# Four-layer vision network with selective scan, convolution, linear attention and spectral mixing

A Trainium2 kernel in Tile, and a series of changes to it. Each change is traced through the code, then its result is given.

`layer0` runs a selective scan over 8 halves (batch and orientation) of 24 phases each. A phase handles 8 channels by 16 states on 128 partitions in 4 chunks of 1024 columns, scanned forward and then backward on the vector engine, with the decay factors exponentiated by the scalar engine into PSUM. Preparation of the next batch, the transposed copies and the output projection of the previous batch are generators in `aside`, which `piece` advances step by step between the scan instructions; they pass data through DRAM tiles such as `delta_s`, `du_s`, `bc_s` and `y_s`. Dependencies on tiles are recorded in the order in which the code issues accesses, so a load waits only for writes issued before it. `layers123` then applies a convolution, attention, two feed-forward blocks in 8-bit floats and a Fourier-domain block, batch by batch.

## The inputs

The reference program's inputs, by name, type and shape:

~~~text
x: float32 [4, 64, 64, 96]
L0_conv_W_in: float32 [384, 96]
L0_conv_conv_w: float32 [192, 192, 3, 3]
L0_conv_conv_b: float32 [192]
L0_conv_x_proj_w: float32 [38, 192]
L0_conv_dt_proj_w: float32 [192, 6]
L0_conv_dt_proj_b: float32 [192]
L0_conv_A_logs: float32 [192, 16]
L0_conv_Ds: float32 [192]
L0_conv_W_out: float32 [96, 192]
L1_conv_dw_kernel: float32 [3, 3, 1, 96]
L1_conv_dw_bias: float32 [96]
L1_conv_pw_kernel: float32 [1, 1, 96, 96]
L1_conv_pw_bias: float32 [96]
L1_conv_gamma: float32 [96]
L1_conv_beta: float32 [96]
L1_conv_moving_mean: float32 [96]
L1_conv_moving_var: float32 [96]
L2_attn_Wqkv: float32 [96, 288]
L2_attn_bqkv: float32 [288]
L2_attn_Wff: float32 [96, 96]
L2_attn_bff: float32 [96]
L2_ffn_W1: float32 [384, 96]
L2_ffn_b1: float32 [384]
L2_ffn_W2: float32 [96, 384]
L2_ffn_b2: float32 [96]
L3_attn_w1: float32 [192, 96]
L3_attn_bn1_gamma: float32 [192]
L3_attn_bn1_beta: float32 [192]
L3_attn_bn1_mean: float32 [192]
L3_attn_bn1_var: float32 [192]
L3_attn_r: float32 [192, 192]
L3_attn_i: float32 [192, 192]
L3_attn_rb: float32 [192]
L3_attn_ib: float32 [192]
L3_attn_w2: float32 [96, 192]
L3_attn_bn2_gamma: float32 [96]
L3_attn_bn2_beta: float32 [96]
L3_attn_bn2_mean: float32 [96]
L3_attn_bn2_var: float32 [96]
L3_ffn_W1: float32 [384, 96]
L3_ffn_b1: float32 [384]
L3_ffn_W2: float32 [96, 384]
L3_ffn_b2: float32 [96]
~~~

## The kernel

This version passes the check below.

~~~python
from contextlib import ExitStack
import numpy as np
import concourse.bass as bass
import concourse.tile as tile
from concourse import mybir
from concourse._compat import with_exitstack
F32 = mybir.dt.float32
F16 = mybir.dt.float16
F8 = mybir.dt.float8e5
AF = mybir.ActivationFunctionType
ALU = mybir.AluOpType
PSUM = bass.MemoryType.PSUM
DRAM = bass.MemoryType.DRAM
NB = 4
HW = 64
L = HW * HW
C = 96
DI = 192
NS = 16
NG = DI // 8
RK = 6
BLK = 512
NBLK = L // BLK
RPB = BLK // HW
HID = 384
N1 = 64
def conv_taps():
    return [(1, 1)] + [(y, x) for y in range(3) for x in range(3) if (y, x) != (1, 1)]
def tap_window(ky, kx, r0):
    dy, dx = ky - 1, kx - 1
    ra, rb = max(0, -dy - r0), min(RPB, HW - dy - r0)
    ca, cb = max(0, -dx), min(HW, HW - dx)
    return dy, dx, ra, rb, ca, cb
CH = 1024
NCH = L // CH
@with_exitstack
def layer0(ctx: ExitStack, tc: tile.TileContext, a: dict, x1):
    nc = tc.nc
    cp = ctx.enter_context(tc.tile_pool(name="a_const", bufs=1))
    big = ctx.enter_context(tc.tile_pool(name="a_big", bufs=1))
    wk = ctx.enter_context(tc.tile_pool(name="a_work", bufs=1))
    dr = ctx.enter_context(tc.tile_pool(name="a_dram", bufs=1, space=DRAM))
    ps = ctx.enter_context(tc.tile_pool(name="a_psum", bufs=1, space=PSUM))
    def const(name, shape, src):
        t = cp.tile(shape, F32, tag=name, name=name)
        nc.sync.dma_start(t, src)
        return t
    gavg = const("gavg", [C, C], a["gavg"])
    w_in = const("w_in", [C, 2 * DI], a["w_inT"])
    conv_w = const("conv_w", [C, 2, 9, DI], a["convT"])
    conv_b = const("conv_b", [C, 2], a["conv_b"])
    xproj = const("xproj", [C, 2, RK + 2 * NS], a["xprojT"])
    dt_w = const("dt_w", [RK, DI], a["dt_wT"])
    dt_b = const("dt_b", [C, 2], a["dt_b"])
    w_out = const("w_out", [C, 2, C], a["w_outT"])
    red = const("red", [128, 32], a["red"])
    d4 = const("d4", [C, 2], a["ds"])
    nega = const("nega", [128, NG], a["a_logs"])
    nc.vector.tensor_scalar(d4, d4, 4.0, None, ALU.mult)
    nc.scalar.activation(nega, nega, AF.Exp)
    one = cp.tile([C, 2], F32, tag="one", name="one")
    nc.vector.memset(one[:, 0:1], 1.0)
    nc.vector.memset(one[:, 1:2], -1.0)
    nc.vector.tensor_scalar(nega, nega, -1.0, None, ALU.mult)
    def dram(name, shape):
        return [dr.tile(shape, F32, tag=f"{name}{b}", name=f"{name}{b}") for b in range(NB)]
    delta_s = [dram("delta_s", [DI, L]), dram("deltaT_s", [DI, L])]
    du_s = [dram("du_s", [DI, L]), dram("duT_s", [DI, L])]
    bc_s = [dram("bc_s", [2 * NS, L]), dram("bcT_s", [2 * NS, L])]
    y_s = [dram("y_s", [DI, L]), dram("yT_s", [DI, L])]
    y2_s = dram("y2_s", [DI, L])
    ud_s = dram("ud_s", [DI, L])
    sz_s = dram("sz_s", [DI, L])
    def k2(name, shape=(C, BLK)):
        return wk.tile(list(shape), F32, tag="k2", name=name, bufs=11)
    def k10(name):
        return wk.tile([C, RPB + 2, HW], F32, tag="k10", name=name, bufs=2)
    def pre_psum(name, rows=C, cols=BLK):
        t = ps.tile([128, BLK], F32, tag="pre", name=name, bufs=3)
        return t[:rows, :cols]
    ordered = [False]
    def natural_exp():
        ins = nc.scalar.preload_act_table_set("natural_log_exp_and_others")
        if not ordered[0]:
            tc.keep_in_program_order(ins)
    def turn(src, dst):
        n = src.shape[0]
        yield "short"
        t = wk.tile([C, L], F32, tag="turn", name="turn")
        nc.sync.dma_start(t[:n, :], src)
        for q in range(NCH):
            yield "short"
            o = wk.tile([C, CH], F32, tag="turned", name="turned", bufs=2)
            w = CH // HW
            nc.scalar.copy(
                o[:n, :].rearrange("p (w h) -> p w h", h=HW),
                t[:n, :].rearrange("p (h w) -> p w h", w=HW)[:, q * w : (q + 1) * w, :],
            )
            nc.scalar.dma_start(dst[:, q * CH : (q + 1) * CH], o[:n, :])
    def pre(b):
        x = a["xT"][:, b * L : (b + 1) * L]
        stats = wk.tile([C, NBLK, 6], F32, tag="stats", name="stats")
        for i in range(0, NBLK, 2):
            yield "short"
            for k in (i, i + 1):
                xs = k2("xs")
                nc.sync.dma_start(xs, x[:, k * BLK : (k + 1) * BLK])
                nc.vector.bn_stats(stats[:, k, :], xs)
        yield "short"
        mv = wk.tile([C, 2], F32, tag="mv", name="mv")
        nc.vector.bn_aggr(mv, stats.rearrange("p a b -> p (a b)"))
        gn = wk.tile([C, 4], F32, tag="gn", name="gn", bufs=2)
        pm = pre_psum("pm", C, 1)
        nc.tensor.matmul(pm, lhsT=gavg, rhs=mv[:, 0:1], start=True, stop=True)
        yield "short"
        nc.vector.tensor_copy(gn[:, 2:3], pm)
        nc.vector.tensor_tensor(gn[:, 3:4], mv[:, 0:1], gn[:, 2:3], ALU.subtract)
        nc.vector.tensor_tensor(gn[:, 3:4], gn[:, 3:4], gn[:, 3:4], ALU.mult)
        nc.vector.tensor_tensor(gn[:, 3:4], gn[:, 3:4], mv[:, 1:2], ALU.add)
        pv = pre_psum("pv", C, 1)
        nc.tensor.matmul(pv, lhsT=gavg, rhs=gn[:, 3:4], start=True, stop=True)
        yield "short"
        nc.vector.tensor_scalar(gn[:, 3:4], pv, 1e-5, None, ALU.add)
        yield "long"
        nc.scalar.activation(gn[:, 3:4], gn[:, 3:4], AF.Sqrt)
        natural_exp()
        yield "short"
        nc.vector.reciprocal(gn[:, 0:1], gn[:, 3:4])
        nc.vector.tensor_tensor(gn[:, 1:2], gn[:, 2:3], gn[:, 0:1], ALU.mult)
        nc.vector.tensor_scalar(gn[:, 1:2], gn[:, 1:2], -1.0, None, ALU.mult)
        def rows_of(i):
            r0 = RPB * i
            return r0, max(r0 - 1, 0), min(r0 + RPB + 1, HW)
        def load_x(i):
            _, lo, hi = rows_of(i)
            xb = k10("xb")
            nc.sync.dma_start(
                xb[:, : hi - lo, :], x[:, lo * HW : hi * HW].rearrange("p (r w) -> p r w", w=HW)
            )
            return xb
        nxt = load_x(0)
        late = []
        for i in range(NBLK):
            r0, lo, hi = rows_of(i)
            n = hi - lo
            cols = slice(i * BLK, (i + 1) * BLK)
            def store(dst, src):
                late.append((dst, src))
            def flush():
                for dst, src in late:
                    nc.sync.dma_start(dst, src)
                late.clear()
            yield "short"
            flush()
            xb = nxt
            nc.scalar.activation(
                xb[:, :n, :], xb[:, :n, :], AF.Identity, scale=gn[:, 0:1], bias=gn[:, 1:2]
            )
            if i + 1 < NBLK:
                nxt = load_x(i + 1)
            xp = wk.tile([C, 2, RPB + 2, HW], F32, tag="xp", name="xp")
            parts = ((0, 5), (5, n))
            def project(c):
                ps_ = []
                for ra, rb in parts:
                    p = pre_psum("p_xp", C, (rb - ra) * HW)
                    nc.tensor.matmul(
                        p, lhsT=w_in[:, c * C : (c + 1) * C], rhs=xb[:, ra:rb, :],
                        start=True, stop=True,
                    )
                    ps_.append(p)
                return ps_
            def projected(c, ps_):
                for (ra, rb), p in zip(parts, ps_):
                    nc.scalar.copy(xp[:, c, ra:rb, :], p.rearrange("p (r w) -> p r w", w=HW))
            p0 = project(0)
            yield "short"
            projected(0, p0)
            p1 = project(1)
            yield "short"
            projected(1, p1)
            u = wk.tile([C, 2, BLK], F32, tag="u", name="u", bufs=2)
            def conv(oc):
                p = pre_psum("p_conv")
                pr = p.rearrange("p (r w) -> p r w", w=HW)
                todo = [(t, kc) for t in conv_taps() for kc in range(2)]
                for k, ((ky, kx), kc) in enumerate(todo):
                    dy, dx, ra, rb, ca, cb = tap_window(ky, kx, r0)
                    at = r0 + dy - lo
                    nc.tensor.matmul(
                        pr[:, ra:rb, ca:cb],
                        lhsT=conv_w[:, kc, ky * 3 + kx, oc * C : (oc + 1) * C],
                        rhs=xp[:, kc, at + ra : at + rb, ca + dx : cb + dx],
                        start=(k == 0), stop=(k == len(todo) - 1),
                    )
                return p
            def gate(c):
                p = pre_psum("p_z")
                nc.tensor.matmul(
                    p, lhsT=w_in[:, DI + c * C : DI + (c + 1) * C],
                    rhs=xb[:, r0 - lo : r0 - lo + RPB, :], start=True, stop=True,
                )
                return p
            pc = [conv(0)]
            yield "short"
            pc.append(conv(1))
            yield "short"
            pz = [gate(0)]
            yield "long"
            nc.scalar.activation(u[:, 0, :], pc[0], AF.Silu, bias=conv_b[:, 0:1])
            pz.append(gate(1))
            nc.scalar.activation(u[:, 1, :], pc[1], AF.Silu, bias=conv_b[:, 1:2])
            for c in range(2):
                sz = k2("sz")
                nc.scalar.activation(sz, pz[c], AF.Silu)
                nc.scalar.dma_start(sz_s[b][c * C : (c + 1) * C, cols], sz)
            natural_exp()
            yield "short"
            for c in range(2):
                ud = k2("ud")
                nc.scalar.mul(ud, u[:, c, :], d4[:, c : c + 1])
                nc.scalar.dma_start(ud_s[b][c * C : (c + 1) * C, cols], ud)
            px = pre_psum("p_xd", RK + 2 * NS)
            for c in range(2):
                nc.tensor.matmul(
                    px, lhsT=xproj[:, c, :], rhs=u[:, c, :], start=(c == 0), stop=(c == 1)
                )
            yield "short"
            xd = k2("xd", (RK + 2 * NS, BLK))
            nc.scalar.copy(xd, px)
            nc.scalar.dma_start(bc_s[0][b][:, cols], xd[RK : RK + 2 * NS, :])
            def step(c):
                p = pre_psum("p_dt")
                nc.tensor.matmul(
                    p, lhsT=dt_w[:, c * C : (c + 1) * C], rhs=xd[:RK, :], start=True, stop=True
                )
                return p
            def exponentials(c, p):
                e, r = k2("e"), k2("r")
                nc.scalar.activation(e, p, AF.Abs, bias=dt_b[:, c : c + 1])
                nc.scalar.activation(r, p, AF.Relu, bias=dt_b[:, c : c + 1])
                nc.scalar.activation(e, e, AF.Exp, scale=-1.0)
                return e, r
            def logarithms(e):
                w, lg = k2("w"), k2("lg")
                nc.scalar.activation(w, e, AF.Identity, bias=one[:, 0:1])
                nc.scalar.activation(lg, w, AF.Ln)
                nc.scalar.activation(w, w, AF.Identity, bias=one[:, 1:2])
                return w, lg
            def sums(c, e, r, w, lg):
                rows = slice(c * C, (c + 1) * C)
                nc.gpsimd.tensor_tensor(w, w, e, ALU.subtract)
                nc.gpsimd.tensor_tensor(r, r, lg, ALU.add)
                yield "short"
                nc.gpsimd.tensor_tensor(r, r, w, ALU.subtract)
                store(delta_s[0][b][rows, cols], r)
                du = k2("du")
                nc.gpsimd.tensor_tensor(du, r, u[:, c, :], ALU.mult)
                store(du_s[0][b][rows, cols], du)
            pd = step(0)
            yield "short"
            e0, r0_ = exponentials(0, pd)
            pd = step(1)
            yield "short"
            w0, lg0 = logarithms(e0)
            yield "short"
            e1, r1 = exponentials(1, pd)
            for k in sums(0, e0, r0_, w0, lg0):
                yield k
                flush()
                w1, lg1 = logarithms(e1)
            yield "short"
            flush()
            for k in sums(1, e1, r1, w1, lg1):
                yield k
        yield "short"
        flush()
    def turns(b):
        yield from turn(bc_s[0][b], bc_s[1][b])
        for c in range(2):
            rows = slice(c * C, (c + 1) * C)
            yield from turn(delta_s[0][b][rows, :], delta_s[1][b][rows, :])
            yield from turn(du_s[0][b][rows, :], du_s[1][b][rows, :])
    def turn_back(b):
        for c in range(2):
            rows = slice(c * C, (c + 1) * C)
            yield from turn(y_s[1][b][rows, :], y2_s[b][rows, :])
    def post(b):
        def load(i, c):
            rows, cols = slice(c * C, (c + 1) * C), slice(i * BLK, (i + 1) * BLK)
            ts = []
            for name, src in (("y_in", y_s[0]), ("u_in", ud_s), ("y2_in", y2_s), ("sz_in", sz_s)):
                t = k2(name)
                nc.sync.dma_start(t, src[b][rows, cols])
                ts.append(t)
            return ts
        yield "short"
        held = load(0, 0)
        for i in range(NBLK):
            cols = slice(i * BLK, (i + 1) * BLK)
            p = pre_psum("p_out")
            for c in range(2):
                yield "short"
                y, u, y2, sz = held
                if (i, c) != (NBLK - 1, 1):
                    held = load(i + c, 1 - c)
                nc.gpsimd.tensor_tensor(y, y, u, ALU.add)
                nc.gpsimd.tensor_tensor(y, y, y2, ALU.add)
                yield "short"
                nc.gpsimd.tensor_tensor(y, y, sz, ALU.mult)
                nc.tensor.matmul(p, lhsT=w_out[:, c, :], rhs=y, start=(c == 0), stop=(c == 1))
            xr = k2("xr")
            nc.sync.dma_start(xr, a["xT"][:, b * L + i * BLK : b * L + (i + 1) * BLK])
            yield "short"
            nc.vector.tensor_tensor(xr, p, xr, ALU.add)
            nc.scalar.activation(xr, xr, AF.Relu)
            nc.scalar.dma_start(x1[b][:, cols], xr)
    def chunk(q):
        return slice(q * CH, (q + 1) * CH)
    halves = [(b, o) for b in range(NB) for o in ((0, 1) if b < NB - 1 else (1, 0))]
    phases = [(b, g, o) for b, o in halves for g in range(NG)]
    N = len(phases)
    dls, Bs, Ss, reps, pys = {}, {}, {}, {}, {}
    def load_delta(n, q):
        if n < N:
            b, g, o = phases[n]
            t = dls[n, q] = big.tile([128, CH], F32, tag="dl", name="dl", bufs=6)
            nc.sync.dma_start(
                t, delta_s[o][b][g * 8 : g * 8 + 8, chunk(q)].unsqueeze(0).broadcast_to([NS, 8, CH])
            )
    def load_du(n, q):
        if n < N:
            b, g, o = phases[n]
            t = Bs[n, q] = big.tile([128, CH], F32, tag="B", name="B", bufs=8)
            nc.sync.dma_start(
                t, du_s[o][b][g * 8 : g * 8 + 8, chunk(q)].unsqueeze(0).broadcast_to([NS, 8, CH])
            )
    def load_rep(h, k, q):
        if h < len(halves):
            b, o = halves[h]
            t = reps[h, k, q] = big.tile([128, CH], F32, tag=f"rep{k}", name=f"rep{k}", bufs=NCH)
            nc.sync.dma_start(
                t,
                bc_s[o][b][k * NS : (k + 1) * NS, chunk(q)].unsqueeze(1).broadcast_to([NS, 8, CH]),
            )
    def times_b(n, q):
        if n < N:
            nc.gpsimd.tensor_tensor(Bs[n, q], Bs[n, q], reps[n // NG, 0, q], ALU.mult)
    def times_c(n, q):
        if n >= 0:
            nc.gpsimd.tensor_tensor(Ss[n, q], Ss[n, q], reps[n // NG, 1, q], ALU.mult)
    def decay(n, q):
        if n < N:
            pa = ps.tile([128, CH], F32, tag="pa", name="pa", bufs=2)
            g = phases[n][1]
            nc.scalar.activation(pa, dls[n, q], AF.Exp, scale=nega[:, g : g + 1])
            return pa
    def reduce(n, q):
        if n < 0:
            return
        if q % 2 == 1:
            pys[n, q // 2] = ps.tile([128, BLK], F32, tag="py", name="py")
        py = pys[n, q // 2]
        for k in range(2):
            at = 32 * (2 * (q % 2) + k)
            nc.tensor.matmul(
                py[at : at + 32, :], lhsT=red, rhs=Ss[n, q][:, k * BLK : (k + 1) * BLK],
                start=True, stop=True,
            )
    def result(n, half):
        if n < 0:
            return
        b, g, o = phases[n]
        ys = wk.tile([128, BLK], F32, tag="ys", name="ys", bufs=2)
        nc.scalar.copy(ys, pys.pop((n, half)))
        for j in range(4):
            i = 4 * half + j
            nc.scalar.dma_start(
                y_s[o][b][g * 8 : g * 8 + 8, i * BLK : (i + 1) * BLK], ys[32 * j : 32 * j + 8, :]
            )
    aside = []
    first = []
    def piece(long=True):
        while aside:
            if not first:
                first.append(next(aside[0], None))
            if first[0] == "long" and not long:
                return False
            if first.pop() is not None:
                first.append(next(aside[0], None))
                return True
            aside.pop(0)
        return False
    def surroundings(h):
        b, o = halves[h]
        if h % 2 == 0:
            if h == 0:
                yield from turns(0)
            if b > 0:
                yield from turn_back(b - 1)
                yield from post(b - 1)
            if b + 1 < NB:
                yield from pre(b + 1)
                yield from turns(b + 1)
        elif b + 1 == NB:
            yield from turn_back(b)
    for _ in pre(0):
        pass
    for q in range(NCH):
        load_rep(0, 0, q)
        load_du(0, q)
        load_delta(0, q)
        times_b(0, q)
    for q in range(NCH):
        load_rep(0, 1, q)
        load_du(1, q)
    with tc.manual_schedule():
        ordered[0] = True
        pa = decay(0, 0)
        last = {}
        for n in range(N + 1):
            h = n // NG
            end = n == N
            for q in range(NCH):
                if q == 0:
                    load_du(n + 1, 3) if n > 0 else None
                if q < 2:
                    load_delta(n + 1, q)
                if n % NG == 0 and n > 0 and q > 0:
                    load_rep(h, 1, q - 1)
                later = decay(n, q + 1) if q < 3 else decay(n, 2)
                if q == 0:
                    times_c(n - 1, 0)
                times_b(n + 1, q)
                if q == 0:
                    result(n - 1, 1)
                if q < 2:
                    reduce(n - 1, 1 - q)
                if q == 2:
                    result(n - 1, 0)
                if end:
                    continue
                s = Ss[n, q] = big.tile([128, CH], F32, tag="S", name="S", bufs=6)
                nc.vector.tensor_tensor_scan(
                    s, pa, Bs[n, q], Ss[n, q - 1][:, CH - 1 : CH] if q else 0.0, ALU.mult, ALU.add
                )
                if q < 3:
                    pa = later
                last[0] = later
            if end:
                break
            if n % NG == 0 and n > 0:
                load_rep(h, 1, 3)
            if n % NG == 1:
                aside.append(surroundings(h))
            for k, q in enumerate(reversed(range(NCH))):
                if k < 2:
                    load_delta(n + 1, 2 + k)
                if k > 0:
                    load_du(n + 2, k - 1)
                if n % NG == NG - 2:
                    load_rep(h + 1, 0, k)
                if k == 1:
                    pa, later = later, decay(n, 1)
                elif k == 2:
                    pa, later = later, decay(n, 0)
                elif k == 3:
                    pa, later = later, decay(n + 1, 0)
                R = Bs[n, q]
                nc.vector.tensor_tensor_scan(
                    R[:, ::-1], pa[:, ::-1], R[:, ::-1],
                    Bs[n, q + 1][:, 0:1] if k else 0.0, ALU.mult, ALU.add,
                )
                nc.vector.tensor_tensor(Ss[n, q], Ss[n, q], R, ALU.add)
                if k > 0:
                    times_c(n, q + 1)
                if k > 1:
                    reduce(n, q + 2)
                for _ in range(2 if k == 0 else 1):
                    piece(long=k == 0)
            pa = later
        while piece():
            pass
    ordered[0] = False
    for _ in post(NB - 1):
        pass
@with_exitstack
def layers123(ctx: ExitStack, tc: tile.TileContext, a: dict, x1, out):
    nc = tc.nc
    cp = ctx.enter_context(tc.tile_pool(name="b_const", bufs=1))
    big = ctx.enter_context(tc.tile_pool(name="b_big", bufs=2))
    setup = ExitStack()
    tmp = setup.enter_context(tc.tile_pool(name="b_setup", bufs=4))
    ps = ctx.enter_context(tc.tile_pool(name="b_psum", bufs=6, space=PSUM))
    def psum(name, rows=128, cols=BLK, tag="mm", bufs=6):
        return ps.tile([128, BLK], F32, tag=tag, name=name, bufs=bufs)[:rows, :cols]
    turn = [0]
    def evacuate(dst, src, relu=False):
        turn[0] ^= 1
        if turn[0]:
            nc.scalar.activation(dst, src, AF.Relu if relu else AF.Copy)
        elif relu:
            nc.vector.tensor_scalar(dst, src, 0.0, None, ALU.max)
        else:
            nc.vector.tensor_copy(dst, src)
    def const(name, shape, src):
        t = cp.tile(shape, F32, tag=name, name=name)
        nc.sync.dma_start(t, src)
        return t
    def scratch(name, shape):
        return tmp.tile(shape, F32, tag="w_tmp", name=name)
    ident = const("ident", [128, 128], a["ident"])
    mean_w = const("mean_w", [C, C], a["mean_w"])
    head_mask = const("head_mask", [C, C], a["head_mask"])
    dft1 = const("dft1", [128, 2, N1], a["dft1"])
    idft1 = const("idft1", [128, 2, N1], a["idft1"])
    def rsqrt(t, eps):
        nc.vector.tensor_scalar(t, t, eps, None, ALU.add)
        nc.scalar.activation(t, t, AF.Sqrt)
        nc.vector.reciprocal(t, t)
    pw = const("pw", [C, C], a["pw"])
    dw = const("dw", [C, 9], a["dw"])
    l1v = const("l1v", [C, 6], a["l1v"])
    taps = cp.tile([C, 9, C], F32, tag="taps", name="taps")
    for t in range(9):
        nc.vector.tensor_scalar(taps[:, t, :], pw, dw[:, t : t + 1], None, ALU.mult)
    l1s = cp.tile([C, 2], F32, tag="l1s", name="l1s")
    nc.vector.tensor_copy(l1s[:, 0:1], l1v[:, 5:6])
    rsqrt(l1s[:, 0:1], 1e-3)
    nc.vector.tensor_tensor(l1s[:, 0:1], l1s[:, 0:1], l1v[:, 2:3], ALU.mult)
    p = psum("p_dwb", C, 1)
    nc.tensor.matmul(p, lhsT=pw, rhs=l1v[:, 0:1], start=True, stop=True)
    nc.vector.tensor_tensor(l1s[:, 1:2], p, l1v[:, 1:2], ALU.add)
    nc.vector.tensor_tensor(l1s[:, 1:2], l1s[:, 1:2], l1v[:, 4:5], ALU.subtract)
    nc.vector.tensor_tensor(l1s[:, 1:2], l1s[:, 1:2], l1s[:, 0:1], ALU.mult)
    nc.vector.tensor_tensor(l1s[:, 1:2], l1s[:, 1:2], l1v[:, 3:4], ALU.add)
    wk_a = const("wk_a", [C + 1, C], a["wk_a"])
    wv_a = const("wv_a", [C + 1, C], a["wv_a"])
    wqT = const("wqT", [C, C], a["wqT"])
    bq = const("bq", [C, 1], a["bq"])
    wff = const("wff", [C, C], a["wff"])
    bff = const("bff", [C, 1], a["bff"])
    def quantised(name, shape, src):
        t = scratch(name + "_f", shape)
        nc.sync.dma_start(t, src)
        q = cp.tile(shape, F8, tag=name, name=name)
        nc.vector.tensor_copy(q, t, saturate=False)
        return q
    def ffn_weights(n):
        w1 = quantised(f"w1_{n}", [C, HID], a[f"{n}_W1T"])
        w2 = quantised(f"w2_{n}", [128, 3, C], a[f"{n}_W2T"])
        biases = []
        for k, shape in (("b1", [128, 3]), ("b2", [C, 1])):
            q = quantised(f"{k}q_{n}", shape, a[f"{n}_{k}"])
            t = cp.tile(shape, F32, tag=f"{k}_{n}", name=f"{k}_{n}")
            nc.vector.tensor_copy(t, q)
            biases.append(t)
        return w1, w2, *biases
    ffn2 = ffn_weights("L2")
    ffn3 = ffn_weights("L3")
    w1s = cp.tile([C + 1, DI], F32, tag="w1s", name="w1s")
    bn1 = {k: scratch(f"bn1_{k}", [C + 1, DI]) for k in ("gamma", "beta", "mean", "var")}
    for k, t in bn1.items():
        nc.sync.dma_start(t, a[f"bn1_{k}"].broadcast_to([C + 1, DI]))
    nc.sync.dma_start(w1s[0:C, :], a["w1T"])
    rsqrt(bn1["var"], 1e-5)
    nc.vector.tensor_tensor(bn1["gamma"], bn1["gamma"], bn1["var"], ALU.mult)
    nc.vector.tensor_tensor(w1s[0:C, :], w1s[0:C, :], bn1["gamma"][0:C, :], ALU.mult)
    nc.vector.tensor_tensor(bn1["mean"], bn1["mean"], bn1["gamma"], ALU.mult)
    nc.vector.tensor_tensor(bn1["beta"], bn1["beta"], bn1["mean"], ALU.subtract)
    nc.vector.tensor_copy(w1s[C : C + 1, :], bn1["beta"][C : C + 1, :])
    filt = cp.tile([128, DI], F32, tag="filt", name="filt")
    nc.sync.dma_start(filt[0:N1, :], a["rd"].broadcast_to([N1, DI]))
    nc.sync.dma_start(filt[N1:128, :], a["idg"].broadcast_to([N1, DI]))
    imp = cp.tile([128, DI], F32, tag="imp", name="imp")
    nc.vector.memset(imp, 0.0)
    nc.sync.dma_start(imp[0:1, :], a["rb"])
    nc.sync.dma_start(imp[N1 : N1 + 1, :], a["ib"])
    nc.vector.tensor_scalar(imp, imp, float(N1), None, ALU.mult)
    w2a = const("w2a", [128, C], a["w2T"][0:128, :])
    w2b = const("w2b", [N1, C], a["w2T"][128:DI, :])
    bn2 = const("bn2", [C, 4], a["bn2"])
    s2 = cp.tile([C, 2], F32, tag="s2", name="s2")
    nc.vector.tensor_copy(s2[:, 0:1], bn2[:, 3:4])
    rsqrt(s2[:, 0:1], 1e-5)
    nc.vector.tensor_tensor(s2[:, 0:1], s2[:, 0:1], bn2[:, 0:1], ALU.mult)
    nc.vector.tensor_tensor(s2[:, 1:2], bn2[:, 2:3], s2[:, 0:1], ALU.mult)
    nc.vector.tensor_tensor(s2[:, 1:2], bn2[:, 1:2], s2[:, 1:2], ALU.subtract)
    setup.close()
    wk = ctx.enter_context(tc.tile_pool(name="b_work", bufs=2))
    def blk(i):
        return slice(i * BLK, (i + 1) * BLK)
    def b16(name):
        return big.tile([128, L], F32, tag="b16", name=name, bufs=2)
    def layer1(b, t):
        x = b16("x1")
        for h in range(2):
            nc.sync.dma_start(x[:C, h * L // 2 : (h + 1) * L // 2], x1[b][:, h * L // 2 : (h + 1) * L // 2])
        x3 = x[:C, :].rearrange("p (r w) -> p r w", w=HW)
        for i in range(NBLK):
            r0 = i * RPB
            p = psum("p_l1", C)
            p3 = p.rearrange("p (r w) -> p r w", w=HW)
            for k, (ky, kx) in enumerate(conv_taps()):
                dy, dx, ra, rb, ca, cb = tap_window(ky, kx, r0)
                nc.tensor.matmul(
                    p3[:, ra:rb, ca:cb], lhsT=taps[:, ky * 3 + kx, :],
                    rhs=x3[:, r0 + dy + ra : r0 + dy + rb, ca + dx : cb + dx],
                    start=(k == 0), stop=(k == 8),
                )
            nc.scalar.activation(t[:, blk(i)], p, AF.Identity, scale=l1s[:, 0:1], bias=l1s[:, 1:2])
    def layernorm(t, dst):
        xc = dst if dst.dtype == F32 else b16("xc")[:C, :]
        for h in range(2):
            half = range(h * NBLK // 2, (h + 1) * NBLK // 2)
            pv = psum("p_var", 128, 16, tag="acc", bufs=2)
            for i in half:
                pm = psum("p_mean", C)
                nc.tensor.matmul(pm, lhsT=mean_w, rhs=t[:, blk(i)], start=True, stop=True)
                nc.vector.tensor_tensor(xc[:, blk(i)], t[:, blk(i)], pm, ALU.subtract)
                sq = wk.tile([C, BLK], F32, tag="sq", name="sq")
                nc.scalar.activation(sq, xc[:, blk(i)], AF.Square)
                for j in range(4):
                    k = (i - half[0]) * 4 + j
                    nc.tensor.matmul(
                        pv[:, k : k + 1], lhsT=sq[:, j * 128 : (j + 1) * 128],
                        rhs=mean_w[:, 0:1], start=True, stop=True,
                    )
            rs = wk.tile([128, 16], F32, tag="rs", name="rs")
            nc.vector.tensor_scalar(rs, pv, 1e-5, None, ALU.add)
            nc.scalar.activation(rs, rs, AF.Sqrt)
            nc.vector.reciprocal(rs, rs)
            for i in half:
                pr = psum("p_rstd", C)
                for j in range(4):
                    k = (i - half[0]) * 4 + j
                    nc.tensor.matmul(
                        pr[:, j * 128 : (j + 1) * 128],
                        lhsT=rs[:, k : k + 1].broadcast_to([128, C]), rhs=ident,
                        start=True, stop=True,
                    )
                if dst.dtype == F32:
                    nc.vector.tensor_tensor(dst[:, blk(i)], xc[:, blk(i)], pr, ALU.mult)
                else:
                    nc.vector.tensor_tensor(
                        dst[:, blk(i)], xc[:, blk(i)], pr, ALU.mult, saturate=False
                    )
    def attention(t):
        ln = b16("ln_a")[:C, :]
        layernorm(t, ln)
        pg = psum("p_gram", C + 1, C + 1, tag="acc", bufs=2)
        for i in range(NBLK):
            pt = psum("p_tok", 128, 4 * C).rearrange("p (j c) -> p j c", c=C)
            for j in range(4):
                at = i * BLK + j * 128
                nc.tensor.transpose(pt[:, j, :], ln[:, at : at + 128], ident[:C, :C])
            lt = wk.tile([128, 4, C + 1], F32, tag="lt", name="lt")
            nc.gpsimd.memset(lt[:, :, C : C + 1], 1.0)
            evacuate(lt[:, :, 0:C], pt)
            for j in range(4):
                nc.tensor.matmul(
                    pg, lhsT=lt[:, j, :], rhs=lt[:, j, :],
                    start=(i == 0 and j == 0), stop=(i == NBLK - 1 and j == 3),
                )
        def small(name, rows, cols=C):
            return wk.tile([rows, cols], F32, tag="at", name=name, bufs=4)
        def product(name, rows, lhsT, rhs):
            p = psum("p_" + name, rows, C)
            nc.tensor.matmul(p, lhsT=lhsT, rhs=rhs, start=True, stop=True)
            return p
        gram = small("gram", C + 1, C + 1)
        nc.vector.tensor_copy(gram, pg)
        gk = small("gk", C + 1)
        nc.vector.tensor_copy(gk, product("gk", C + 1, gram, wk_a))
        vk = small("vk", C)
        nc.vector.tensor_tensor(vk, product("vk", C, wv_a, gk), head_mask, ALU.mult)
        kvw = small("kvw", C)
        nc.vector.tensor_copy(kvw, product("kvw", C, vk, wff))
        m = small("m", C)
        nc.vector.tensor_copy(m, product("m", C, wqT, kvw))
        bias = wk.tile([C, 1], F32, tag="at_bias", name="at_bias")
        pb = psum("p_bias", C, 1)
        nc.tensor.matmul(pb, lhsT=kvw, rhs=bq, start=True, stop=True)
        nc.vector.tensor_tensor(bias, pb, bff, ALU.add)
        for i in range(NBLK):
            p = psum("p_att", C)
            nc.tensor.matmul(p, lhsT=m, rhs=ln[:, blk(i)], start=True, stop=True)
            nc.vector.scalar_tensor_tensor(
                t[:, blk(i)], p, bias, t[:, blk(i)], ALU.add, ALU.add
            )
    def feed_forward(t, weights, done=None):
        w1, w2, b1, b2 = weights
        q = wk.tile([C, L], F8, tag="q8", name="q8", bufs=1)
        layernorm(t, q)
        for i in range(NBLK):
            y = wk.tile([128, 3, BLK], F16, tag="y16", name="y16")
            for j in range(3):
                p = psum("p_f1")
                nc.tensor.matmul(
                    p, lhsT=w1[:, j * 128 : (j + 1) * 128], rhs=q[:, blk(i)],
                    start=True, stop=True,
                )
                nc.scalar.copy(y[:, j, :], p)
                nc.vector.tensor_scalar(y[:, j, :], y[:, j, :], b1[:, j : j + 1], None, ALU.add)
            h = wk.tile([128, 3, BLK], F8, tag="h8", name="h8")
            nc.vector.tensor_scalar(h, y, 0.0, None, ALU.max, saturate=False)
            p = psum("p_f2", C)
            for j in range(3):
                nc.tensor.matmul(
                    p, lhsT=w2[:, j, :], rhs=h[:, j, :], start=(j == 0), stop=(j == 2)
                )
            z = wk.tile([C, BLK], F16, tag="z16", name="z16")
            nc.scalar.copy(z, p)
            nc.vector.tensor_scalar(z, z, b2, None, ALU.add)
            nc.vector.tensor_tensor(t[:, blk(i)], t[:, blk(i)], z, ALU.add)
            if done is not None:
                done(i)
    def spectral(t):
        ln = b16("ln_s")
        nc.gpsimd.memset(ln[C : C + 1, :], 1.0)
        layernorm(t, ln[:C, :])
        ln3 = ln[: C + 1, :].rearrange("p (n1 n2) -> p n1 n2", n2=N1)
        zs = []
        for hc in range(3):
            hs = slice(hc * N1, (hc + 1) * N1)
            hb = big.tile([128, N1, N1], F32, tag="hb", name="hb", bufs=2)
            for n0 in range(0, N1, 8):
                p = psum("p_h").rearrange("p (n h) -> p n h", h=N1)
                for j in range(8):
                    for half in (0, N1):
                        nc.tensor.matmul(
                            p[half : half + N1, j, :], lhsT=ln3[:, :, n0 + j], rhs=w1s[:, hs],
                            start=True, stop=True,
                        )
                nc.vector.scalar_tensor_tensor(
                    hb[:, n0 : n0 + 8, :], p, 0.0,
                    filt[:, hs].unsqueeze(1).broadcast_to([128, 8, N1]), ALU.max, ALU.mult,
                )
            nc.vector.tensor_tensor(hb[:, 0, :], hb[:, 0, :], imp[:, hs], ALU.add)
            z = big.tile([128, N1, N1], F32, tag="z", name="z", bufs=3)
            for h0 in range(0, N1, 8):
                p = psum("p_dft1").rearrange("p (h k) -> p h k", k=N1)
                for j in range(8):
                    for ri in range(2):
                        nc.tensor.matmul(
                            p[ri * N1 : (ri + 1) * N1, j, :], lhsT=hb[:, :, h0 + j],
                            rhs=dft1[:, ri, :], start=True, stop=True,
                        )
                evacuate(z[:, :, h0 : h0 + 8], p.rearrange("p h k -> p k h"))
            zs.append(z)
        os_ = [
            big.tile([128, N1, C // 2], F32, tag="hb", name=f"o{k}", bufs=2) for k in range(2)
        ]
        for k0 in range(0, N1, 4):
            if k0 % 8 == 0:
                tw = wk.tile([128, 8, 128], F32, tag="tw", name="tw")
                nc.sync.dma_start(tw, a["dft2"][:, k0 : k0 + 8, :])
            pa = psum("p_dft2a").rearrange("p (k m) -> p k m", m=128)
            pb = psum("p_dft2b", N1).rearrange("p (k m) -> p k m", m=128)
            for j in range(4):
                for hc, dst in enumerate((pa[0:N1], pa[N1:128], pb)):
                    nc.tensor.matmul(
                        dst[:, j, :], lhsT=zs[hc][:, k0 + j, :], rhs=tw[:, k0 % 8 + j, :],
                        start=True, stop=True,
                    )
            ya = wk.tile([128, 4, 128], F32, tag="ya", name="ya")
            yb = wk.tile([N1, 4, 128], F32, tag="yb", name="yb")
            evacuate(ya, pa, relu=True)
            evacuate(yb, pb, relu=True)
            po = psum("p_o", 128, 4 * C).rearrange("p (k c) -> p k c", c=C)
            for j in range(4):
                nc.tensor.matmul(po[:, j, :], lhsT=ya[:, j, :], rhs=w2a, start=True, stop=False)
                nc.tensor.matmul(po[:, j, :], lhsT=yb[:, j, :], rhs=w2b, start=False, stop=True)
            for k in range(2):
                evacuate(os_[k][:, k0 : k0 + 4, :], po[:, :, k * C // 2 : (k + 1) * C // 2])
        vs = [big.tile([128, N1 // 2, C], F32, tag="z", name=f"v{k}", bufs=3) for k in range(2)]
        for c0 in range(0, C, 8):
            p = psum("p_idft1").rearrange("p (c n) -> p c n", n=N1)
            for j in range(8):
                c = c0 + j
                for ri in range(2):
                    nc.tensor.matmul(
                        p[ri * N1 : (ri + 1) * N1, j, :],
                        lhsT=os_[c // (C // 2)][:, :, c % (C // 2)],
                        rhs=idft1[:, ri, :], start=True, stop=True,
                    )
            for k in range(2):
                evacuate(
                    vs[k][:, :, c0 : c0 + 8],
                    p[:, :, k * N1 // 2 : (k + 1) * N1 // 2].rearrange("p c n -> p n c"),
                )
        t3 = t.rearrange("p (n1 n2) -> p n2 n1", n2=N1)
        for n0 in range(0, N1, 8):
            tw = wk.tile([128, 8, N1], F32, tag="itw", name="itw")
            nc.sync.dma_start(tw, a["idft2"][:, n0 : n0 + 8, :])
            p = psum("p_idft2", C).rearrange("p (n m) -> p n m", m=N1)
            for j in range(8):
                n = n0 + j
                nc.tensor.matmul(
                    p[:, j, :], lhsT=vs[n // (N1 // 2)][:, n % (N1 // 2), :], rhs=tw[:, j, :],
                    start=True, stop=True,
                )
            o = wk.tile([C, 8, N1], F32, tag="o_bn", name="o_bn")
            nc.scalar.activation(o, p, AF.Identity, scale=s2[:, 0:1], bias=s2[:, 1:2])
            nc.vector.tensor_tensor(
                t3[:, n0 : n0 + 8, :], t3[:, n0 : n0 + 8, :], o, ALU.add
            )
    for b in range(NB):
        t = big.tile([C, L], F32, tag="t", name="t", bufs=2)
        layer1(b, t)
        attention(t)
        feed_forward(t, ffn2)
        spectral(t)
        def store(i):
            nc.sync.dma_start(out[:, b * L + i * BLK : b * L + (i + 1) * BLK], t[:, blk(i)])
        feed_forward(t, ffn3, store)
def kernel_body(tc: tile.TileContext, a: dict, out):
    with tc.tile_pool(name="x1", bufs=1, space=DRAM) as dr:
        x1 = [dr.tile([C, L], F32, tag=f"x1_{b}", name=f"x1_{b}") for b in range(NB)]
        layer0(tc, a, x1)
        layers123(tc, a, x1, out)
def host_layout(i):
    f = lambda v: np.ascontiguousarray(v)
    cols = lambda v, n: f(v.reshape(n, -1).T)
    o = {}
    o["xT"] = f(i["x"].reshape(NB * L, C).T)
    o["w_inT"] = f(i["L0_conv_W_in"].T)
    w = i["L0_conv_conv_w"].reshape(DI, 2, C, 9)
    o["convT"] = f(w.transpose(2, 1, 3, 0))
    o["conv_b"] = cols(i["L0_conv_conv_b"], 2)
    o["xprojT"] = f(i["L0_conv_x_proj_w"].reshape(RK + 2 * NS, 2, C).transpose(2, 1, 0))
    o["dt_wT"] = f(i["L0_conv_dt_proj_w"].T)
    o["dt_b"] = cols(i["L0_conv_dt_proj_b"], 2)
    o["a_logs"] = f(i["L0_conv_A_logs"].reshape(NG, 8, NS).transpose(2, 1, 0).reshape(128, NG))
    o["ds"] = cols(i["L0_conv_Ds"], 2)
    o["w_outT"] = f(i["L0_conv_W_out"].reshape(C, 2, C).transpose(2, 1, 0))
    ch = np.arange(C) // 3
    o["gavg"] = (ch[:, None] == ch[None, :]).astype(np.float32) / np.float32(3)
    o["red"] = (np.arange(128)[:, None] % 8 == np.arange(32)[None, :]).astype(np.float32)
    o["ident"] = np.eye(128, dtype=np.float32)
    o["mean_w"] = np.full((C, C), 1.0 / C, np.float32)
    head = np.arange(C) // 16
    o["head_mask"] = (head[:, None] == head[None, :]).astype(np.float32) * np.float32(16**-0.5)
    o["pw"] = f(i["L1_conv_pw_kernel"].reshape(C, C))
    o["dw"] = f(i["L1_conv_dw_kernel"].reshape(9, C).T)
    o["l1v"] = f(
        np.stack(
            [i["L1_conv_" + k] for k in ("dw_bias", "pw_bias", "gamma", "beta", "moving_mean", "moving_var")],
            axis=1,
        )
    )
    w, v = i["L2_attn_Wqkv"], i["L2_attn_bqkv"]
    o["wk_a"] = f(np.concatenate([w[:, C : 2 * C], v[None, C : 2 * C]]))
    o["wv_a"] = f(np.concatenate([w[:, 2 * C :], v[None, 2 * C :]]))
    o["wqT"] = f(w[:, :C].T)
    o["bq"] = f(v[:C].reshape(C, 1))
    o["wff"] = f(i["L2_attn_Wff"])
    o["bff"] = f(i["L2_attn_bff"].reshape(C, 1))
    for n in ("L2", "L3"):
        o[f"{n}_W1T"] = f(i[f"{n}_ffn_W1"].T)
        o[f"{n}_W2T"] = f(i[f"{n}_ffn_W2"].reshape(C, 3, 128).transpose(2, 1, 0))
        o[f"{n}_b1"] = cols(i[f"{n}_ffn_b1"], 3)
        o[f"{n}_b2"] = f(i[f"{n}_ffn_b2"].reshape(C, 1))
    for k in ("gamma", "beta", "mean", "var"):
        o[f"bn1_{k}"] = f(i[f"L3_attn_bn1_{k}"].reshape(1, DI))
    o["w1T"] = f(i["L3_attn_w1"].T)
    o["rd"] = f(np.diagonal(i["L3_attn_r"]).reshape(1, DI))
    o["idg"] = f(np.diagonal(i["L3_attn_i"]).reshape(1, DI))
    o["rb"] = f(i["L3_attn_rb"].reshape(1, DI))
    o["ib"] = f(i["L3_attn_ib"].reshape(1, DI))
    o["w2T"] = f(i["L3_attn_w2"].T)
    o["bn2"] = f(np.stack([i["L3_attn_bn2_" + k] for k in ("gamma", "beta", "mean", "var")], axis=1))
    n = np.arange(N1)
    turn = lambda k: np.exp(2j * np.pi * (k % L) / L)
    def pairs(m, axis):
        return f(
            np.concatenate(
                [np.concatenate([m.real, m.imag], axis), np.concatenate([-m.imag, m.real], axis)]
            ).astype(np.float32)
        )
    e = turn(L // N1 * n[:, None] * n[None, :])
    o["dft1"] = pairs(e.conj()[:, None, :], 1)
    o["idft1"] = pairs(e[:, None, :], 1)
    m = turn(n[:, None, None] * (n[None, :, None] + N1 * n[None, None, :])) / N1
    o["dft2"] = pairs(m.conj(), 2)
    m = turn(n[:, None, None] * (N1 * n[None, None, :] + n[None, :, None])) / N1
    o["idft2"] = f(np.concatenate([m.real, -m.imag]).astype(np.float32))
    return o
def kernel(**inputs):
    import concourse.bacc as bacc
    from concourse.bass_utils import run_bass_kernel_spmd
    nc = bacc.Bacc("TRN2", target_bir_lowering=False, num_devices=1)
    arrays, args = {}, {}
    for name, v in host_layout({k: np.asarray(v) for k, v in inputs.items()}).items():
        arrays[f"in_{name}"] = v
        args[name] = nc.dram_tensor(
            f"in_{name}", v.shape, mybir.dt.from_np(v.dtype), kind="ExternalInput"
        ).ap()
    out = nc.dram_tensor("out_0", (C, NB * L), F32, kind="ExternalOutput").ap()
    with tile.TileContext(nc) as tc:
        kernel_body(tc, args, out)
    r = run_bass_kernel_spmd(nc, [arrays], core_ids=[0])
    return np.ascontiguousarray(np.asarray(r.results[0]["out_0"]).T).reshape(NB, HW, HW, C)
~~~

## The check

Each version is built for the chip and then run in the instruction-level simulator with its race detector on. The run must end, and the outputs must be finite and agree with the reference within bounds. A version can fail by a data race (a PSUM bank conflict among them), a semaphore race, a deadlock, NaN or inf, wrong values, a read of memory that it has not written, or a refusal by the build. The simulator fills memory that was never written with NaN and refuses most reads of bytes that still belong to an earlier tile. Tile gives a tile its slot at its first write; tiles of one tag take their slots in the order in which the code first writes them, while other ready work may be reordered; a deadlock over slots is found when the kernel is built.

## Change 1, to the kernel above

~~~diff
--- before.py
+++ after.py
@@ -100,12 +100,14 @@
     def pre(b):
         x = a["xT"][:, b * L : (b + 1) * L]
         stats = wk.tile([C, NBLK, 6], F32, tag="stats", name="stats")
-        for i in range(0, NBLK, 2):
-            yield "short"
-            for k in (i, i + 1):
-                xs = k2("xs")
-                nc.sync.dma_start(xs, x[:, k * BLK : (k + 1) * BLK])
-                nc.vector.bn_stats(stats[:, k, :], xs)
+        held = []
+        for i in range(NBLK + 2):
+            yield "short"
+            if i >= 2:
+                nc.vector.bn_stats(stats[:, i - 2, :], held[i - 2])
+            if i < NBLK:
+                held.append(k2("xs"))
+                nc.sync.dma_start(held[i], x[:, i * BLK : (i + 1) * BLK])
         yield "short"
         mv = wk.tile([C, 2], F32, tag="mv", name="mv")
         nc.vector.bn_aggr(mv, stats.rearrange("p a b -> p (a b)"))
@@ -182,9 +184,12 @@
             u = wk.tile([C, 2, BLK], F32, tag="u", name="u", bufs=2)
             def conv(oc):
                 p = pre_psum("p_conv")
+                pc.append(p)
                 pr = p.rearrange("p (r w) -> p r w", w=HW)
                 todo = [(t, kc) for t in conv_taps() for kc in range(2)]
                 for k, ((ky, kx), kc) in enumerate(todo):
+                    if k % 3 == 0:
+                        yield "matmul"
                     dy, dx, ra, rb, ca, cb = tap_window(ky, kx, r0)
                     at = r0 + dy - lo
                     nc.tensor.matmul(
@@ -193,7 +198,6 @@
                         rhs=xp[:, kc, at + ra : at + rb, ca + dx : cb + dx],
                         start=(k == 0), stop=(k == len(todo) - 1),
                     )
-                return p
             def gate(c):
                 p = pre_psum("p_z")
                 nc.tensor.matmul(
@@ -201,10 +205,10 @@
                     rhs=xb[:, r0 - lo : r0 - lo + RPB, :], start=True, stop=True,
                 )
                 return p
-            pc = [conv(0)]
-            yield "short"
-            pc.append(conv(1))
-            yield "short"
+            pc = []
+            yield from conv(0)
+            yield from conv(1)
+            yield "matmul"
             pz = [gate(0)]
             yield "long"
             nc.scalar.activation(u[:, 0, :], pc[0], AF.Silu, bias=conv_b[:, 0:1])
@@ -320,7 +324,7 @@
     halves = [(b, o) for b in range(NB) for o in ((0, 1) if b < NB - 1 else (1, 0))]
     phases = [(b, g, o) for b, o in halves for g in range(NG)]
     N = len(phases)
-    dls, Bs, Ss, reps, pys = {}, {}, {}, {}, {}
+    dls, Bs, Ss, reps, pys, yss = {}, {}, {}, {}, {}, {}
     def load_delta(n, q):
         if n < N:
             b, g, o = phases[n]
@@ -368,29 +372,33 @@
                 start=True, stop=True,
             )
     def result(n, half):
+        if n >= 0:
+            ys = yss[n, half] = wk.tile([128, BLK], F32, tag="ys", name="ys", bufs=2)
+            nc.scalar.copy(ys, pys.pop((n, half)))
+    def store_result(n, half):
         if n < 0:
             return
         b, g, o = phases[n]
-        ys = wk.tile([128, BLK], F32, tag="ys", name="ys", bufs=2)
-        nc.scalar.copy(ys, pys.pop((n, half)))
+        ys = yss.pop((n, half))
         for j in range(4):
             i = 4 * half + j
-            nc.scalar.dma_start(
+            nc.sync.dma_start(
                 y_s[o][b][g * 8 : g * 8 + 8, i * BLK : (i + 1) * BLK], ys[32 * j : 32 * j + 8, :]
             )
     aside = []
     first = []
-    def piece(long=True):
+    def pieces(**most):
         while aside:
             if not first:
                 first.append(next(aside[0], None))
-            if first[0] == "long" and not long:
-                return False
-            if first.pop() is not None:
+            if first[0] is None:
+                first.pop()
+                aside.pop(0)
+            elif most.get(first[0], 0) == 0:
+                return
+            else:
+                most[first.pop()] -= 1
                 first.append(next(aside[0], None))
-                return True
-            aside.pop(0)
-        return False
     def surroundings(h):
         b, o = halves[h]
         if h % 2 == 0:
@@ -417,7 +425,6 @@
     with tc.manual_schedule():
         ordered[0] = True
         pa = decay(0, 0)
-        last = {}
         for n in range(N + 1):
             h = n // NG
             end = n == N
@@ -434,6 +441,10 @@
                 times_b(n + 1, q)
                 if q == 0:
                     result(n - 1, 1)
+                if q == 1:
+                    store_result(n - 1, 1)
+                if q == 3:
+                    store_result(n - 1, 0)
                 if q < 2:
                     reduce(n - 1, 1 - q)
                 if q == 2:
@@ -446,7 +457,7 @@
                 )
                 if q < 3:
                     pa = later
-                last[0] = later
+                pieces(matmul=1)
             if end:
                 break
             if n % NG == 0 and n > 0:
@@ -466,21 +477,25 @@
                     pa, later = later, decay(n, 0)
                 elif k == 3:
                     pa, later = later, decay(n + 1, 0)
-                R = Bs[n, q]
                 nc.vector.tensor_tensor_scan(
-                    R[:, ::-1], pa[:, ::-1], R[:, ::-1],
-                    Bs[n, q + 1][:, 0:1] if k else 0.0, ALU.mult, ALU.add,
-                )
-                nc.vector.tensor_tensor(Ss[n, q], Ss[n, q], R, ALU.add)
+                    pa[:, ::-1], pa[:, ::-1], Bs[n, q][:, ::-1],
+                    edge if k else 0.0, ALU.mult, ALU.add,
+                )
+                if k < 3:
+                    edge = wk.tile([128, 1], F32, tag="edge", name="edge", bufs=2)
+                    nc.vector.tensor_copy(edge, pa[:, 0:1])
+                nc.vector.tensor_tensor(Ss[n, q], Ss[n, q], pa, ALU.add)
                 if k > 0:
                     times_c(n, q + 1)
                 if k > 1:
                     reduce(n, q + 2)
-                for _ in range(2 if k == 0 else 1):
-                    piece(long=k == 0)
+                if k == 0:
+                    pieces(matmul=1, short=2, long=1)
+                else:
+                    pieces(matmul=1, short=1)
             pa = later
-        while piece():
-            pass
+        while aside:
+            pieces(matmul=9, short=9, long=9)
     ordered[0] = False
     for _ in post(NB - 1):
         pass
~~~

The change splits the convolutions into "matmul" pieces rationed by pieces, delays bn_stats, moves y_s stores to store_result, and writes the reverse scan into pa with an edge tile. Two things are to be checked: whether pa and edge keep their values until their last readers, and whether the budgets given to pieces let surroundings write delta_s, du_s and bc_s before the next half's loads are issued.

In the backward loop the scan writes `pa`; the copy into `edge` and the add into `Ss[n, q]` read it. Both are issued before the next `decay`, which takes over that "pa" slot. Each `edge` is read once, by the scan of the next k, before a new one is made. Both keep their values.

A phase admits 5 "short", 8 "matmul" and, at `k == 0` only, one "long". `surroundings(4)` is appended at n = 97, and `load_rep(h + 1, 0, k)` opens half (3, 1) at n = 142: 45 phases. `turn_back(1)`, `post(1)` and the start of `pre(3)` hold 10 + 41 + 13 = 64 shorts, so the `Sqrt` long comes no earlier than phase 14 and block 0's long no earlier than phase 16.

Between block longs lie 11 shorts and 13 matmuls, 4 phases, which puts block 7's no earlier than phase 44. Nine shorts of `pre(3)` remain; phases 44 and 45 supply at most ten, and the tenth would only load `t` in `turn`. At n = 142, `load_rep(6, 0, 0)` precedes `pieces` and reads `bcT_s` of batch 3, still unwritten.

Verdict: it produces NaN or inf.

Result: the version produced NaN or inf.

~~~text
NonfiniteError: bcT_s3_126 has 131072 nan elements, 100%
~~~

## Change 2, to the kernel above

~~~diff
--- before.py
+++ after.py
@@ -219,16 +219,17 @@
             for c in range(2):
                 ud = k2("ud")
                 nc.scalar.mul(ud, u[:, c, :], d4[:, c : c + 1])
-                nc.scalar.dma_start(ud_s[b][c * C : (c + 1) * C, cols], ud)
+                store(ud_s[b][c * C : (c + 1) * C, cols], ud)
             px = pre_psum("p_xd", RK + 2 * NS)
             for c in range(2):
                 nc.tensor.matmul(
                     px, lhsT=xproj[:, c, :], rhs=u[:, c, :], start=(c == 0), stop=(c == 1)
                 )
             yield "short"
+            flush()
             xd = k2("xd", (RK + 2 * NS, BLK))
             nc.scalar.copy(xd, px)
-            nc.scalar.dma_start(bc_s[0][b][:, cols], xd[RK : RK + 2 * NS, :])
+            store(bc_s[0][b][:, cols], xd[RK : RK + 2 * NS, :])
             def step(c):
                 p = pre_psum("p_dt")
                 nc.tensor.matmul(
@@ -251,7 +252,7 @@
                 rows = slice(c * C, (c + 1) * C)
                 nc.gpsimd.tensor_tensor(w, w, e, ALU.subtract)
                 nc.gpsimd.tensor_tensor(r, r, lg, ALU.add)
-                yield "short"
+                yield "sum"
                 nc.gpsimd.tensor_tensor(r, r, w, ALU.subtract)
                 store(delta_s[0][b][rows, cols], r)
                 du = k2("du")
~~~

The change routes the ud_s and bc_s stores through store and flush on the sync queue instead of the scalar queue, and renames the yield inside sums to "sum". Two things are to be checked: whether flush issues each queued ud and xd store before a later k2 tile needs its slot, and whether piece advances past "sum" so that all stores precede the reads by turns and post.

A block first-writes 15 "k2" tiles on 11 slots: two `sz`, two `ud`, `xd`, then `e`, `r`, `w`, `lg` twice, then two `du`. Eleven places on, the two `ud` are followed by the two `du`, and `xd` by the next block's first `sz`. The added `flush()` issues both `ud` stores before `xd` is written; the `flush()` in the loop over `sums(0, e0, r0_, w0, lg0)` issues the `xd` store before the second `w`. Each store is issued ahead of the tile that needs its slot.

`piece` stops only at `first[0] == "long" and not long`, so "sum" passes. Counts stay: 14 pieces per block, 122 per `pre`. The fullest `surroundings` has 10 + 41 + 122 + 25 = 198 pieces; nine longs cost at most three extra calls each, 225 in all, and 45 phases of five calls before the next batch's first load give 225.

Inside `pre`, the closing `flush()` precedes `turns`, and `post` comes in a later `surroundings` or, for the last batch, after the phase loop. The Trainium skill's page "DMA: Bandwidth & Descriptors" says a shared queue orders no data; the recorded dependency makes each reader wait for the store's completion.

Verdict: it passes the check.

Result: the version passed the check.

## Change 3, to the kernel above

~~~diff
--- before.py
+++ after.py
@@ -100,12 +100,14 @@
     def pre(b):
         x = a["xT"][:, b * L : (b + 1) * L]
         stats = wk.tile([C, NBLK, 6], F32, tag="stats", name="stats")
-        for i in range(0, NBLK, 2):
-            yield "short"
-            for k in (i, i + 1):
-                xs = k2("xs")
-                nc.sync.dma_start(xs, x[:, k * BLK : (k + 1) * BLK])
-                nc.vector.bn_stats(stats[:, k, :], xs)
+        held = []
+        for i in range(NBLK + 2):
+            yield "short"
+            if i >= 2:
+                nc.vector.bn_stats(stats[:, i - 2, :], held[i - 2])
+            if i < NBLK:
+                held.append(k2("xs"))
+                nc.sync.dma_start(held[i], x[:, i * BLK : (i + 1) * BLK])
         yield "short"
         mv = wk.tile([C, 2], F32, tag="mv", name="mv")
         nc.vector.bn_aggr(mv, stats.rearrange("p a b -> p (a b)"))
@@ -182,9 +184,12 @@
             u = wk.tile([C, 2, BLK], F32, tag="u", name="u", bufs=2)
             def conv(oc):
                 p = pre_psum("p_conv")
+                pc.append(p)
                 pr = p.rearrange("p (r w) -> p r w", w=HW)
                 todo = [(t, kc) for t in conv_taps() for kc in range(2)]
                 for k, ((ky, kx), kc) in enumerate(todo):
+                    if k % 3 == 0:
+                        yield "matmul"
                     dy, dx, ra, rb, ca, cb = tap_window(ky, kx, r0)
                     at = r0 + dy - lo
                     nc.tensor.matmul(
@@ -193,7 +198,6 @@
                         rhs=xp[:, kc, at + ra : at + rb, ca + dx : cb + dx],
                         start=(k == 0), stop=(k == len(todo) - 1),
                     )
-                return p
             def gate(c):
                 p = pre_psum("p_z")
                 nc.tensor.matmul(
@@ -201,10 +205,10 @@
                     rhs=xb[:, r0 - lo : r0 - lo + RPB, :], start=True, stop=True,
                 )
                 return p
-            pc = [conv(0)]
-            yield "short"
-            pc.append(conv(1))
-            yield "short"
+            pc = []
+            yield from conv(0)
+            yield from conv(1)
+            yield "matmul"
             pz = [gate(0)]
             yield "long"
             nc.scalar.activation(u[:, 0, :], pc[0], AF.Silu, bias=conv_b[:, 0:1])
@@ -265,15 +269,14 @@
             w0, lg0 = logarithms(e0)
             yield "short"
             e1, r1 = exponentials(1, pd)
-            for k in sums(0, e0, r0_, w0, lg0):
-                yield k
-                flush()
-                w1, lg1 = logarithms(e1)
+            yield from sums(0, e0, r0_, w0, lg0)
             yield "short"
             flush()
-            for k in sums(1, e1, r1, w1, lg1):
-                yield k
-        yield "short"
+            w1, lg1 = logarithms(e1)
+            yield "sum"
+            flush()
+            yield from sums(1, e1, r1, w1, lg1)
+        yield "sum"
         flush()
     def turns(b):
         yield from turn(bc_s[0][b], bc_s[1][b])
@@ -294,7 +297,7 @@
                 nc.sync.dma_start(t, src[b][rows, cols])
                 ts.append(t)
             return ts
-        yield "short"
+        yield "load"
         held = load(0, 0)
         for i in range(NBLK):
             cols = slice(i * BLK, (i + 1) * BLK)
@@ -320,7 +323,7 @@
     halves = [(b, o) for b in range(NB) for o in ((0, 1) if b < NB - 1 else (1, 0))]
     phases = [(b, g, o) for b, o in halves for g in range(NG)]
     N = len(phases)
-    dls, Bs, Ss, reps, pys = {}, {}, {}, {}, {}
+    dls, Bs, Ss, reps, pys, yss = {}, {}, {}, {}, {}, {}
     def load_delta(n, q):
         if n < N:
             b, g, o = phases[n]
@@ -368,23 +371,26 @@
                 start=True, stop=True,
             )
     def result(n, half):
+        if n >= 0:
+            ys = yss[n, half] = wk.tile([128, BLK], F32, tag="ys", name="ys", bufs=2)
+            nc.scalar.copy(ys, pys.pop((n, half)))
+    def store_result(n, half):
         if n < 0:
             return
         b, g, o = phases[n]
-        ys = wk.tile([128, BLK], F32, tag="ys", name="ys", bufs=2)
-        nc.scalar.copy(ys, pys.pop((n, half)))
+        ys = yss.pop((n, half))
         for j in range(4):
             i = 4 * half + j
-            nc.scalar.dma_start(
+            nc.sync.dma_start(
                 y_s[o][b][g * 8 : g * 8 + 8, i * BLK : (i + 1) * BLK], ys[32 * j : 32 * j + 8, :]
             )
     aside = []
     first = []
-    def piece(long=True):
+    def piece(kinds=("matmul", "short", "long")):
         while aside:
             if not first:
                 first.append(next(aside[0], None))
-            if first[0] == "long" and not long:
+            if first[0] is not None and first[0] not in kinds:
                 return False
             if first.pop() is not None:
                 first.append(next(aside[0], None))
@@ -417,7 +423,6 @@
     with tc.manual_schedule():
         ordered[0] = True
         pa = decay(0, 0)
-        last = {}
         for n in range(N + 1):
             h = n // NG
             end = n == N
@@ -434,6 +439,10 @@
                 times_b(n + 1, q)
                 if q == 0:
                     result(n - 1, 1)
+                if q == 1:
+                    store_result(n - 1, 1)
+                if q == 3:
+                    store_result(n - 1, 0)
                 if q < 2:
                     reduce(n - 1, 1 - q)
                 if q == 2:
@@ -446,7 +455,7 @@
                 )
                 if q < 3:
                     pa = later
-                last[0] = later
+                piece(("matmul",))
             if end:
                 break
             if n % NG == 0 and n > 0:
@@ -466,18 +475,20 @@
                     pa, later = later, decay(n, 0)
                 elif k == 3:
                     pa, later = later, decay(n + 1, 0)
-                R = Bs[n, q]
                 nc.vector.tensor_tensor_scan(
-                    R[:, ::-1], pa[:, ::-1], R[:, ::-1],
-                    Bs[n, q + 1][:, 0:1] if k else 0.0, ALU.mult, ALU.add,
-                )
-                nc.vector.tensor_tensor(Ss[n, q], Ss[n, q], R, ALU.add)
+                    pa[:, ::-1], pa[:, ::-1], Bs[n, q][:, ::-1],
+                    edge if k else 0.0, ALU.mult, ALU.add,
+                )
+                if k < 3:
+                    edge = wk.tile([128, 1], F32, tag="edge", name="edge", bufs=2)
+                    nc.vector.tensor_copy(edge, pa[:, 0:1])
+                nc.vector.tensor_tensor(Ss[n, q], Ss[n, q], pa, ALU.add)
                 if k > 0:
                     times_c(n, q + 1)
                 if k > 1:
                     reduce(n, q + 2)
                 for _ in range(2 if k == 0 else 1):
-                    piece(long=k == 0)
+                    piece(("matmul", "short", "long")[: 3 if k == 0 else 2])
             pa = later
         while piece():
             pass
~~~

The change splits pre into more kinds of pieces, selects them in piece by kinds, defers y_s stores to store_result, and writes the reverse scan into pa with an edge tile. Two things are to be checked: whether pa and edge keep their values until their last readers, and whether every kind yielded in pre and post is admitted by some piece call, so that aside drains in time.

The reverse scan reads and writes `pa` in PSUM and takes `Bs[n, q]` and `edge` from SBUF, within the single PSUM tensor input that the Trainium skill's page "PSUM — Partial Sum Buffer" allows. The copy into `edge` and the add into `Ss[n, q]` are issued before the next `decay` takes that slot, and each `edge` serves the scan one k later. Both hold.

`pre` yields "short", "matmul", "long" and now "sum"; `post` begins with "load". The calls admit `("matmul",)`, slices of `("matmul", "short", "long")`, or that default. "sum" and "load" are in none, and `piece` returns False on them without advancing.

`surroundings(0)` runs `turns(0)` and then `pre(1)`. Block 0 writes its 512 columns of `bc_s[0][1]`, computes `w1, lg1 = logarithms(e1)` and reaches `yield "sum"` after 64 pieces, well inside 45 phases of five backward calls. There `aside` stays. At n = 46 `load_rep(2, 0, 0)` reads columns 0 to 1023: block 1's 512 are unwritten, so half the load is NaN. The "load" in `post(0)` is a second fault, but it enters only with `surroundings(2)`.

Verdict: it produces NaN or inf.

Result: the version produced NaN or inf.

~~~text
NonfiniteError: bc_s1_120 has 65536 nan elements, 50%
~~~

## Change 4, to the kernel above

~~~diff
--- before.py
+++ after.py
@@ -85,7 +85,7 @@
             tc.keep_in_program_order(ins)
     def turn(src, dst):
         n = src.shape[0]
-        yield "short"
+        yield "load"
         t = wk.tile([C, L], F32, tag="turn", name="turn")
         nc.sync.dma_start(t[:n, :], src)
         for q in range(NCH):
@@ -100,12 +100,14 @@
     def pre(b):
         x = a["xT"][:, b * L : (b + 1) * L]
         stats = wk.tile([C, NBLK, 6], F32, tag="stats", name="stats")
-        for i in range(0, NBLK, 2):
-            yield "short"
-            for k in (i, i + 1):
-                xs = k2("xs")
-                nc.sync.dma_start(xs, x[:, k * BLK : (k + 1) * BLK])
-                nc.vector.bn_stats(stats[:, k, :], xs)
+        held = []
+        for i in range(NBLK + 2):
+            yield "short"
+            if i >= 2:
+                nc.vector.bn_stats(stats[:, i - 2, :], held[i - 2])
+            if i < NBLK:
+                held.append(k2("xs"))
+                nc.sync.dma_start(held[i], x[:, i * BLK : (i + 1) * BLK])
         yield "short"
         mv = wk.tile([C, 2], F32, tag="mv", name="mv")
         nc.vector.bn_aggr(mv, stats.rearrange("p a b -> p (a b)"))
@@ -182,9 +184,12 @@
             u = wk.tile([C, 2, BLK], F32, tag="u", name="u", bufs=2)
             def conv(oc):
                 p = pre_psum("p_conv")
+                pc.append(p)
                 pr = p.rearrange("p (r w) -> p r w", w=HW)
                 todo = [(t, kc) for t in conv_taps() for kc in range(2)]
                 for k, ((ky, kx), kc) in enumerate(todo):
+                    if k % 3 == 0:
+                        yield "matmul"
                     dy, dx, ra, rb, ca, cb = tap_window(ky, kx, r0)
                     at = r0 + dy - lo
                     nc.tensor.matmul(
@@ -193,7 +198,6 @@
                         rhs=xp[:, kc, at + ra : at + rb, ca + dx : cb + dx],
                         start=(k == 0), stop=(k == len(todo) - 1),
                     )
-                return p
             def gate(c):
                 p = pre_psum("p_z")
                 nc.tensor.matmul(
@@ -201,10 +205,10 @@
                     rhs=xb[:, r0 - lo : r0 - lo + RPB, :], start=True, stop=True,
                 )
                 return p
-            pc = [conv(0)]
-            yield "short"
-            pc.append(conv(1))
-            yield "short"
+            pc = []
+            yield from conv(0)
+            yield from conv(1)
+            yield "matmul"
             pz = [gate(0)]
             yield "long"
             nc.scalar.activation(u[:, 0, :], pc[0], AF.Silu, bias=conv_b[:, 0:1])
@@ -320,7 +324,7 @@
     halves = [(b, o) for b in range(NB) for o in ((0, 1) if b < NB - 1 else (1, 0))]
     phases = [(b, g, o) for b, o in halves for g in range(NG)]
     N = len(phases)
-    dls, Bs, Ss, reps, pys = {}, {}, {}, {}, {}
+    dls, Bs, Ss, reps, pys, yss = {}, {}, {}, {}, {}, {}
     def load_delta(n, q):
         if n < N:
             b, g, o = phases[n]
@@ -368,23 +372,26 @@
                 start=True, stop=True,
             )
     def result(n, half):
+        if n >= 0:
+            ys = yss[n, half] = wk.tile([128, BLK], F32, tag="ys", name="ys", bufs=2)
+            nc.scalar.copy(ys, pys.pop((n, half)))
+    def store_result(n, half):
         if n < 0:
             return
         b, g, o = phases[n]
-        ys = wk.tile([128, BLK], F32, tag="ys", name="ys", bufs=2)
-        nc.scalar.copy(ys, pys.pop((n, half)))
+        ys = yss.pop((n, half))
         for j in range(4):
             i = 4 * half + j
-            nc.scalar.dma_start(
+            nc.sync.dma_start(
                 y_s[o][b][g * 8 : g * 8 + 8, i * BLK : (i + 1) * BLK], ys[32 * j : 32 * j + 8, :]
             )
     aside = []
     first = []
-    def piece(long=True):
+    def piece(kinds=("matmul", "short", "long")):
         while aside:
             if not first:
                 first.append(next(aside[0], None))
-            if first[0] == "long" and not long:
+            if first[0] is not None and first[0] not in kinds:
                 return False
             if first.pop() is not None:
                 first.append(next(aside[0], None))
@@ -417,7 +424,6 @@
     with tc.manual_schedule():
         ordered[0] = True
         pa = decay(0, 0)
-        last = {}
         for n in range(N + 1):
             h = n // NG
             end = n == N
@@ -434,6 +440,10 @@
                 times_b(n + 1, q)
                 if q == 0:
                     result(n - 1, 1)
+                if q == 1:
+                    store_result(n - 1, 1)
+                if q == 3:
+                    store_result(n - 1, 0)
                 if q < 2:
                     reduce(n - 1, 1 - q)
                 if q == 2:
@@ -446,7 +456,7 @@
                 )
                 if q < 3:
                     pa = later
-                last[0] = later
+                piece(("matmul",))
             if end:
                 break
             if n % NG == 0 and n > 0:
@@ -466,18 +476,20 @@
                     pa, later = later, decay(n, 0)
                 elif k == 3:
                     pa, later = later, decay(n + 1, 0)
-                R = Bs[n, q]
                 nc.vector.tensor_tensor_scan(
-                    R[:, ::-1], pa[:, ::-1], R[:, ::-1],
-                    Bs[n, q + 1][:, 0:1] if k else 0.0, ALU.mult, ALU.add,
-                )
-                nc.vector.tensor_tensor(Ss[n, q], Ss[n, q], R, ALU.add)
+                    pa[:, ::-1], pa[:, ::-1], Bs[n, q][:, ::-1],
+                    edge if k else 0.0, ALU.mult, ALU.add,
+                )
+                if k < 3:
+                    edge = wk.tile([128, 1], F32, tag="edge", name="edge", bufs=2)
+                    nc.vector.tensor_copy(edge, pa[:, 0:1])
+                nc.vector.tensor_tensor(Ss[n, q], Ss[n, q], pa, ALU.add)
                 if k > 0:
                     times_c(n, q + 1)
                 if k > 1:
                     reduce(n, q + 2)
                 for _ in range(2 if k == 0 else 1):
-                    piece(long=k == 0)
+                    piece(("matmul", "short", "long")[: 3 if k == 0 else 2])
             pa = later
         while piece():
             pass
~~~

The change marks the start of turn as "load", splits the convolutions into "matmul" pieces, selects pieces by kinds, defers y_s stores to store_result, and scans backward into pa. Two things are to be checked: whether every kind yielded by turn and pre is admitted by some piece call before the data is loaded, and whether edge carries the boundary value of pa from each reverse chunk to the next.

`turn` now begins with `yield "load"`. The forward loop calls `piece(("matmul",))`, the backward loop passes two or three entries of `("matmul", "short", "long")`, and the closing `while piece()` uses the same three as default. No call names "load", and `piece` returns False when `first[0] not in kinds`, leaving the generator where it is.

`surroundings(0)`, appended at n = 1, starts with `turns(0)`, whose first step is `turn(bc_s[0][0], bc_s[1][0])`. Its first kind is "load", so every later call returns False: `t` is never loaded, and neither the five turns of batch 0 nor `pre(1)` behind them runs. `pre(0)` is unaffected, being exhausted by a plain `for`, so half 0 has its data. Half 1 is (0, 1). At n = 22, k = 0, `load_rep(h + 1, 0, k)` reads 16 rows by 1024 columns of `bc_s[1][0]`, the tile `bcT_s` of batch 0, with no write issued before it.

For the edge, `tensor_copy(edge, pa[:, 0:1])` follows the scan that fills `pa`, and the next k takes it as initial value with 2 slots available; that carry is correct. The load of `bcT_s` still brings in only NaN.

Verdict: it produces NaN or inf.

Result: the version produced NaN or inf.

~~~text
NonfiniteError: bcT_s0_123 has 131072 nan elements, 100%
~~~
